# A change to a kernel

A Trainium2 kernel in raw Bass. Each change is traced through the code before it is run; then its result is given, and at the end why.

## The inputs

From the reference program:

~~~python
kernel_name = 'mk_seq_preln_d1_jaxref_r8_c4ad2c'
~~~

The reference program's inputs, by name, type and shape:

~~~text
L0_attn_x: float32 [8, 512, 128]
L0_attn_Wq: float32 [128, 16, 64]
L0_attn_bq: float32 [16, 64]
L0_attn_Wk: float32 [128, 16, 64]
L0_attn_bk: float32 [16, 64]
L0_attn_Wv: float32 [128, 16, 64]
L0_attn_bv: float32 [16, 64]
L0_attn_Wo: float32 [16, 64, 128]
L0_attn_bo: float32 [128]
L0_attn_gamma: float32 [128]
L0_attn_beta: float32 [128]
L0_ffn_router_w: float32 [64, 128]
L0_ffn_e_bias: float32 [64]
L0_ffn_Wg: float32 [64, 128, 64]
L0_ffn_Wu: float32 [64, 128, 64]
L0_ffn_Wd: float32 [64, 64, 128]
L0_ffn_SWg: float32 [128, 128]
L0_ffn_SWu: float32 [128, 128]
L0_ffn_SWd: float32 [128, 128]
~~~

## The kernel

This version passes the check below. Parts that the changes do not touch are left out, as marked.

~~~python
from contextlib import ExitStack
import concourse.bass as bass
from concourse import mybir
P = 128
F32 = mybir.dt.float32
F16 = mybir.dt.float16
BF16 = mybir.dt.bfloat16
ALU = mybir.AluOpType
ACT = mybir.ActivationFunctionType
AX = mybir.AxisListType
B, S, D = 8, 512, 128
H, K = 16, 64
HP = H // 2
PAIRS = B * HP
QT = S // P
TOK = B * S
NT = TOK // P
E, G, TOPG, TOPK = 64, 8, 4, 8
# ... lines 19 to 58 left out
def layer(nc, x, Wq, bq, Wk, bk, Wv, bv, Wo, bo, gamma, beta, router_w, e_bias,
          Wg, Wu, Wd, SWg, SWu, SWd, out):
    with ExitStack() as ctx:
        def sem(name):
            return ctx.enter_context(nc.semaphore(name))
        ARENA = 53200
        arena = ctx.enter_context(nc.sbuf_tensor("arena", [P, ARENA], F32))
        top = [0]
        def take(words, at=None):
            if at is None:
                at = top[0]
                top[0] += words
                assert top[0] <= ARENA, top[0]
            return arena[:, at:at + words]
        def f16(ap):
            return ap.bitcast(F16)
        xn = take(NT * D).rearrange("p (t d) -> p t d", t=NT)
        xT_hi_at, xT_lo_at = top[0], top[0] + TOK // 2
# ... lines 77 to 87 left out
        wq_hi, wq_lo, wk_hi, wk_lo, wv_hi, wv_lo = (
# ... lines 89 to 99 left out
        numlo_at = top[0]
# ... lines 101 to 111 left out
        raw_q, raw_k = (take(H * K, num_at + i * H * K) for i in range(2))
# ... lines 113 to 117 left out
        stat = take(8 * NT).rearrange("p (k t) -> p k t", k=8)
# ... lines 119 to 145 left out
        xin.append(tiles4(take(S)))
        for ring in (fT_hi, fT_lo):
            ring.append(f16(take(S // 2)))
        top[0] = stack_at + 2 * 2 * 4 * S // 2
        coef_rows.append(take(S)[0:E, :])
        prod = take(2 * S).rearrange("p (r q) -> p r q", r=2)
        hid = take(6 * S, num_at).rearrange("p (r q) -> p r q", r=6)
        hid_hi, hid_lo = (f16(take(6 * S // 2)).rearrange("p (r q) -> p r q", r=6) for _ in range(2))
        ysb = take(S)
        assert top[0] <= stack_at + 4 * 2 * 4 * S // 2 + 2 * 4 * S // 2
        coef_hbm = [nc.dram_tensor(f"coef_rows{i}", (E, S), F32, kind="Internal").ap() for i in range(2)]
        bank = [ctx.enter_context(nc.psum_tensor(f"bank{i}", [P, 1024], F32)) for i in range(4)]
        ps8 = [bank[i // 2][:, (i % 2) * 512:(i % 2) * 512 + 512] for i in range(8)]
        ps_st = [ps8[0], ps8[1], ps8[2]]
        ps_ctx = ps8[3]
        ps_proj = ps8[6]
        ps_turn = ps8[7]
        ps_gate = [ps8[4], ps8[0], ps8[1]]
# ... lines 164 to 170 stand in the diff
        w_in = [sem("w_in0"), sem("w_in1")]
        w_hi_done = sem("w_hi_done")
        w_split = sem("w_split")
        dve_step = sem("dve_step")
        act_step = sem("act_step")
        bv_spread = sem("bv_spread")
        a_norm = sem("a_norm")
        a_shift = sem("a_shift")
# ... lines 179 to 184 left out
        a_rstd = sem("a_rstd")
        qk_proj = sem("qk_proj")
        qk_hi = sem("qk_hi")
        qk_lo = sem("qk_lo")
# ... lines 189 to 193 left out
        max_done = sem("max_done")
# ... lines 195 to 199 left out
        exp_done = sem("exp_done")
# ... lines 201 to 245 left out
        def bank_c(m):
            return ps_turn
# ... lines 248 to 251 left out
        def work(m):
            return work_0 if m == 0 else work_n
        def x2(m):
            return xn[:, m * QT:(m + 1) * QT, :]
        def sfc(m):
            return tiles4(halves(xf)[0] if m == 0 else sfc_n)
# ... lines 258 to 268 stand in the diff
            for p, s in pieces:
                run(p, p % HP, p // HP, (s,))
        def wait(eng, s, value):
            if isinstance(value, int) and value <= 0:
                return
            eng.wait_ge(s, value)
        def upto(value, most):
            return min(value, most) if isinstance(value, int) else value
        def valid(pair, off=0):
            return not isinstance(pair, int) or 0 <= pair + off < PAIRS
        def steps(run, eng):
            for p in range(-3, FIRST):
                run(p, p % UNROLL, p // HP)
            with eng.Fori(0, (LOOP_END - FIRST) // UNROLL) as i:
                for u in range(UNROLL):
                    run(i * UNROLL + (FIRST + u), (FIRST + u) % UNROLL, i + (FIRST + u) // HP)
            for p in range(LOOP_END, PAIRS):
                run(p, p % UNROLL, p // HP)
        def batch_of(u, batch, off):
            return (u + off) % HP, batch + (u + off) // HP
        def blocks(eng, run):
            for n in range(B):
                run(n, n % 2, n == B - 1)
        block = ctx.enter_context(nc.Block())
        @block.sync
        def _(sp):
            xv = x.rearrange("b (t p) d -> p (b t) d", p=P)
            def vector(dst, src, done):
                with nc.allow_non_contiguous_dma(reason="small vectors"):
                    sp.dma_start(dst, src.rearrange("h k -> (h k)").rearrange("(n p) -> p n", p=P)).then_inc(done, 16)
            sp.dma_start(xn[:, 0:QT, :], xv[:, 0:QT, :]).then_inc(in_x0, 16)
            sp.dma_start(raw_q, Wq.rearrange("d h k -> d (h k)")).then_inc(in_qk, 16)
# ... lines 301 to 307 stand in the diff
                             Wo.rearrange("h k d -> (h k) d").rearrange("(n p) d -> p n d", p=P)).then_inc(in_vo, 16)
            def load_rest():
                vector(bv_c, bv, in_rest)
                for dst, src in ((gamma_b, gamma), (beta_b, beta), (bo_b, bo), (ebias_b, e_bias)):
                    sp.dma_start(dst, src.partition_broadcast(P)).then_inc(in_rest, 16)
# ... lines 313 to 318 stand in the diff
                return slice(n, n + 1) if isinstance(n, int) else bass.ds(n, 1)
            def load_x(m, r):
                sp.dma_start(xin[r], xb[rows(m)].rearrange("o p t d -> p (o t) d")).then_inc(x_in[r], 16)
            def turn(p, u):
                if valid(p, -2):
                    sp.wait_ge(ctx_lo, p - 2 + 1)
                    wait(sp, y_ps, p - 4 + 1)
                    for dst, src in ((ctxT_hi, ctx_h), (ctxT_lo, ctx_l)):
                        sp.dma_start_transpose(dst[:, u % 2, :].rearrange("p (t q) -> p t q", t=QT),
                                               src).then_inc(turned[u % 2], 16)
            def spread(r, k):
                for h in range(2):
                    sp.dma_start(coef_b[h * EXPERT:(h + 1) * EXPERT, (k - 1) % 4, :],
                                 coef_hbm[r][2 * k - 2 + h:2 * k - 1 + h, :].broadcast_to([EXPERT, S])
                                 ).then_inc(coef_in[(k - 1) % 4], 16)
            def run(p, u, batch):
                t = p + 3
                if p == ROUTE_0 - 1:
                    sp.wait_ge(scores_t, 8 * (p - 1))
                    load_x(0, 0)
                if valid(t):
                    wait(sp, scores_t, 8 * p)
                    r, z, odd = (u + 3) % 4, (u + 3) % 2, (u + 3) % 2
                    sp.wait_ge(qk_lo, 2 * t + 2)
                    for h in range(2):
                        a = flat[h * K:(h + 1) * K, z, :, :]
                        high, low = stack[0:K, r, h, :, :], stack[K:P, r, h, :, :]
                        if h == 0:
                            sp.dma_start(high[:, Q1:Q2 + 1, :], a[:, ZQH:ZQH + 1, :].broadcast_to([K, 2, S])).then_inc(stacked[odd], 16)
                            sp.dma_start(high[:, K1:K2 + 1, :], a[:, ZKH:ZKL + 1, :]).then_inc(stacked[odd], 16)
                            sp.dma_start(low[:, Q1:K1 + 1:2, :], a[:, ZQL:ZKH + 1:2, :]).then_inc(stacked[odd], 16)
# ... lines 350 to 359 stand in the diff
                    sp.wait_ge(scores_t, 8 * (PAIRS - 2))
                    sp.wait_ge(coef_out, 16)
                    for k in (1, 2):
                        spread(0, k)
                turn(p, u)
                w = p + 2
                if u % 2 == 0 and (not isinstance(w, int) or 0 <= w < PAIRS):
                    v, vb = batch_of(u, batch, 2)
                    tile, r = vb * (HP // 2) + v // 2 + 1, (v // 2 + 1) % 2
                    wait(sp, w_split, tile - 1)
                    j = tile - 1
                    e2 = slice(2 * j, 2 * j + 2) if isinstance(j, int) else bass.ds(j * 2, 2)
                    for n, src in enumerate((Wg, Wu)):
                        sp.dma_start(w_raw[:, r, n, :].rearrange("p (e i) -> p e i", e=2),
                                     src[e2].rearrange("e h i -> h e i")).then_inc(w_in[r], 16)
                    sp.dma_start(w_raw[:, r, 2, :], Wd[e2].rearrange("e i h -> (e i) h")).then_inc(w_in[r], 16)
            for p in range(-3, PAIRS):
                run(p, p % HP, p // HP)
            def send(n, r):
                sp.wait_ge(out_ready, n + 1)
                sp.dma_start(ov[rows(n)].rearrange("o p t d -> p (o t) d"), x2(n)).then_inc(out_sent, 16)
            def run_block(n, r, last):
                if n > 0:
                    sp.wait_ge(coef_sb, n + 1)
                    sp.dma_start(coef_hbm[r], coef_rows[r]).then_inc(coef_out, 16)
                    sp.wait_ge(coef_out, n * 16 + 16)
                for k in range(1 if n > 0 else 3, TILES):
                    if k > 4:
                        sp.wait_ge(prod_done, n * TILES + (k - 3))
                    elif n > 0:
                        sp.wait_ge(prod_done, n * TILES + (k - 4))
# ... lines 391 to 400 left out
            blocks(sp, run_block)
            send(B - 1, (B - 1) % 2)
            sp.wait_ge(out_sent, 16 * B)
        @block.gpsimd
        def _(pool):
# ... lines 406 to 410 left out
            pool.memset(v_hi[:, :, :, :, K:K + 1], 1.0).then_inc(pool_const, 1)
            pool.memset(half_pow, -0.5).then_inc(pool_const, 1)
            pool.memset(half_pow_a, -0.5).then_inc(pool_const, 1)
            pool.wait_ge(pool_const, 6)
            pool.memset(negmax, 0.0).then_inc(negmax_zero, 1)
            def deviations(tiles, counted):
# ... lines 417 to 423 stand in the diff
            def constants():
                pool.memset(post_eps, POST_EPS).then_inc(pool_const, 1)
                pool.memset(ln_eps, LN_EPS).then_inc(pool_const, 1)
                pool.memset(minus_one, -1.0).then_inc(pool_const, 1)
                pool.wait_ge(pool_const, 9)
            def route(m, r, k):
                if k in (3, 8):
                    done = m * 2 + (1 if k == 3 else 2)
                    pool.wait_ge(c_var, QT * done)
                    pool.tensor_tensor(veps, mean_var[:, :, 1], post_eps if k == 3 else ln_eps, ALU.add).then_inc(rstd_pow, 1)
                    pool.tensor_tensor(nmean, mean_var[:, :, 0], minus_one, ALU.mult).then_inc(rstd_pow, 1)
                    pool.wait_ge(rstd_pow, 3 * done - 1)
                    pool.tensor_tensor(rstd, veps, half_pow, ALU.pow).then_inc(rstd_pow, 1)
                    pool.wait_ge(rstd_pow, 3 * done)
                    pool.tensor_tensor(shift, nmean, rstd, ALU.mult).then_inc(rstd_done, 1)
                if k == 5:
                    pool.wait_ge(scaled, m + 1)
                    pool.tensor_tensor(ya, ya, gamma_b.unsqueeze(1).broadcast_to([P, QT, D]), ALU.mult).then_inc(gained, 1)
# ... lines 442 to 453 left out
            def run(p, u, batch):
                def lo(s):
                    for h in range(2):
                        pool.wait_ge(exp_done, 8 * p + 2 * s + h + 1)
                        if s == 0 and h == 0:
                            wait(pool, ctx_ps, 2 * (p - 2) + 2)
# ... lines 460 to 462 left out
                def split_weights():
                    v, vb = batch_of(u - u % 2, batch, 2)
                    tile, half = vb * (HP // 2) + v // 2, vb * (HP // 4) + v // 4
                    dst = slice(tile, tile + 1) if isinstance(tile, int) else bass.ds(tile, 1)
                    raw = w_raw[:, v // 2 % 2:v // 2 % 2 + 1, :, :]
                    if u % 2 == 0:
                        pool.wait_ge(w_in[v // 2 % 2], (half + 1) * 48)
                        pool.wait_ge(pool_const, 6)
                        pool.tensor_copy(w_hi[:, dst, :, :], raw).then_inc(w_hi_done, 1)
                    else:
                        pool.wait_ge(w_hi_done, tile + 1)
                        pool.wait_ge(pool_const, 6)
                        pool.tensor_tensor(w_lo[:, dst, :, :], raw, w_hi[:, dst, :, :],
                                           ALU.subtract).then_inc(w_split, 1)
                for s in range(4):
                    if valid(p) and not (isinstance(p, int) and p == PAIRS - 1):
# ... lines 479 to 484 stand in the diff
                    split_weights()
            steps(run, pool)
            def tile(t, r):
                pool.wait_ge(hid_hi_done, t + 1)
                wait(pool, down_done, t - 5)
                for q in range(2):
                    at = slice(q * S // 2, (q + 1) * S // 2)
                    last = pool.tensor_tensor(hid_lo[:, r, at], hid[:, r, at], hid_hi[:, r, at], ALU.subtract)
                last.then_inc(hid_lo_done, 1)
            def run_block(n, r, last):
                for k in range(1, TILES if last else TILES + 1):
                    if not last:
                        for part in (POOL_N if n else POOL_1).get(k, ()):
# ... lines 498 to 502 left out
        def _(act):
            n_act = [0]
            def step(ins):
                ins.then_inc(act_step, 1)
                n_act[0] += 1
            act.wait_ge(pool_const, 3)
            step(nc.scalar.activation(ident16, ident, ACT.Copy))
            for r in range(4):
                for h in range(2):
# ... lines 512 to 536 stand in the diff
                                                    bias=stat[:, 7, at:at + 1], scale=stat[:, 1, at:at + 1])
                    if t == QT - 1:
                        last.then_inc(a_norm, 1)
# ... lines 540 to 545 stand in the diff
                    for t in ((0, 1) if k == 4 else (2, 3)):
                        last = nc.scalar.activation(ya[:, t, :], ya[:, t, :], ACT.Identity,
                                                    bias=shift[:, t:t + 1], scale=rstd[:, t:t + 1])
                    if k == 5:
                        last.then_inc(scaled, 1)
                if k in (9, 10):
                    act.wait_ge(rstd_done, m * 2 + 2)
                    for t in ((0, 1) if k == 9 else (2, 3)):
                        last = nc.scalar.activation(xf[:, t, :], x2(m)[:, t, :], ACT.Identity,
                                                    bias=shift[:, t:t + 1], scale=rstd[:, t:t + 1])
                    if k == 10:
                        last.then_inc(xf_done, 1)
                if k == 11:
                    act.wait_ge(tr_c, m + 1)
                    nc.scalar.activation(fT_hi[r], bank_c(m), ACT.Copy).then_inc(tr_c_hi, 1)
                if k == 14:
                    act.wait_ge(logits, m + 1)
                    rows = bank_c(m)[:, 0:QT * E].rearrange("p (t e) -> p t e", t=QT)
                    if m == 0:
                        nc.scalar.activation(scores(m), rows, ACT.Exp, scale=-1.0).then_inc(logit_exp, 1)
                    else:
                        nc.scalar.activation(scores(m), rows, ACT.Sigmoid).then_inc(sigm, 1)
                if k == 30:
                    act.wait_ge(coef_t, m + 1)
                    wait(act, coef_out, (m - 1) * 16)
                    nc.scalar.activation(coef_rows[r], bank_c(m)[0:E, :], ACT.Copy).then_inc(coef_sb, 1)
            def run(p, u, batch, slots=range(4)):
                t = p + 3
                def hi(which, n):
                    act.wait_ge(qk_proj, 2 * t + which + 1)
# ... lines 576 to 580 left out
                def exponential(j):
                    if not valid(p):
                        return
                    if j == 0:
                        wait(act, ctx_ps, 2 * (p - 2) + 2)
                    act.wait_ge(scores_t, 8 * p + j + 1)
                    nc.scalar.activation(num[:, u % 2, j // 2, j % 2, :], ps_st[ST_BANK[j]], ACT.Exp).then_inc(exp_done, 1)
                for s in slots:
                    if s == 0:
                        if isinstance(p, int) and p == 1:
                            act.wait_ge(dve_step, A_DONE)
# ... lines 592 to 595 left out
                    if s == 1:
                        exponential(2)
                        if valid(p, 1):
                            act.wait_ge(max_done, 4 * (p + 1) + 4)
                            wait(act, maxrow_ps, p)
                            if isinstance(p, int) and p < 1:
                                act.wait_ge(negmax_zero, 1)
                            nc.scalar.activation(negmax[:, :, K:K + 2], rmax[:, (u + 1) % 2, :, :], ACT.Copy,
                                                 bias=EXP_SHIFT / ROW_SCALE, scale=-1.0 / ROW_SCALE).then_inc(negmax_done, 1)
# ... lines 605 to 607 left out
                    if s == 2:
                        if valid(p, 1):
                            act.wait_ge(maxrow_ps, p + 1 + 1)
                            nc.scalar.activation(stack[K:K + 2, (u + 1) % 4, :, Q2, :],
                                                 ps_turn[K:K + 2, :].unsqueeze(1).broadcast_to([2, 2, S]),
                                                 ACT.Copy).then_inc(maxrow, 1)
                        exponential(4)
                        if valid(p, -2):
                            act.wait_ge(ctx_done, 2 * (p - 2) + 2)
                            wait(act, turned[(u + 1) % 2], 32 * ((p - 3) // 2 + 1) if isinstance(p, int)
                                 else batch * (HP // 2 * 32) + 32 * ((u - 3) // 2 + 1))
                            nc.scalar.activation(ctx_h, ctxn[:, u % 2, :, :].rearrange("p t c -> p (t c)"),
                                                 ACT.Copy).then_inc(ctx_hi, 1)
                        exponential(5)
                    if s == 3:
                        exponential(6)
                        if valid(p):
                            act.wait_ge(v_proj, p + 1)
                            wait(act, ctx_ps, 2 * (p - 2) + 2)
                            nc.scalar.activation(v_hi[:, u % 2, :, :, 0:K],
                                                 ps_proj.rearrange("p (t h c) -> p t h c", t=QT, h=2),
                                                 ACT.Copy).then_inc(v_hi_done, 1)
# ... lines 630 to 638 left out
            def hid_hi_tile(t, r):
                act.wait_ge(hid_done, t + 1)
                wait(act, down_done, t - 5)
                nc.scalar.activation(hid_hi[:, r, :], hid[:, r, :], ACT.Copy).then_inc(hid_hi_done, 1)
            def take_sum(n):
                act.wait_ge(down_done, (n + 1) * TILES)
                nc.scalar.activation(ysb, ps_down, ACT.Copy).then_inc(y_copied, 1)
            def run_block(n, r, last):
                for k in range(1, TILES if last else TILES + 1):
# ... lines 648 to 651 left out
                    if isinstance(n, int) and n == 0:
                        tail(run, ACT_TAIL.get(k, ()))
                    if not last:
                        for part in (ACT_N if n else ACT_1).get(k, ()):
# ... lines 656 to 661 left out
            take_sum(B - 1)
        @block.vector
        def _(dve):
            n_step = [0]
            def step(ins):
                ins.then_inc(dve_step, 1)
                n_step[0] += 1
                dve.wait_ge(dve_step, n_step[0])
            def step_no_wait(ins):
                ins.then_inc(dve_step, 1)
                n_step[0] += 1
            stats_a = take(NT * 6, numlo_at).rearrange("p (t k) -> p t k", k=6)
            def statistics(t0, t1):
                for t in range(t0, t1):
                    step_no_wait(nc.vector.bn_stats(stats_a[:, t, :], xn[:, t, :]))
            def variance(t0, t1, expected):
                dve.wait_ge(dve_step, n_step[0])
                m0, m1, c0, c1 = (stats_a[:, t0:t1, i] for i in (1, 4, 2, 5))
                st = stat[:, :, t0:t1]
                step_no_wait(nc.vector.tensor_tensor(st[:, 2, :], m0, m1, ALU.add))
                step_no_wait(nc.vector.tensor_tensor(st[:, 3, :], m0, m1, ALU.subtract))
                step(nc.vector.tensor_tensor(st[:, 4, :], c0, c1, ALU.add))
                step_no_wait(nc.vector.tensor_scalar(st[:, 0, :], st[:, 2, :], 0.5, None, ALU.mult))
                step(nc.vector.scalar_tensor_tensor(out=st[:, 5, :], in0=st[:, 3, :], scalar=0.25,
                                                    in1=st[:, 3, :], op0=ALU.mult, op1=ALU.mult))
                step(nc.vector.scalar_tensor_tensor(out=st[:, 2, :], in0=st[:, 4, :], scalar=1.0 / D,
                                                    in1=st[:, 5, :], op0=ALU.mult, op1=ALU.add))
                step(nc.vector.tensor_scalar(st[:, 6, :], st[:, 2, :], LN_EPS, None, ALU.add))
                assert n_step[0] == expected, (n_step[0], expected)
            dve.wait_ge(in_x0, 16)
            statistics(0, QT)
            variance(0, QT, A_VAR0)
            dve.wait_ge(a_rstd, 1)
            for t in range(QT):
                step_no_wait(nc.vector.tensor_scalar(xn[:, t, :], xn[:, t, :], stat[:, 0, t:t + 1],
                                                     stat[:, 1, t:t + 1], ALU.subtract, ALU.mult))
# ... lines 698 to 731 stand in the diff
                if (p, s) == (0, 3):
# ... lines 733 to 742 stand in the diff
            def route(m, r, k, part=None):
                def own(ins):
                    ins.then_inc(route_step, 1)
                    n_route[0] += 1
                def settled():
                    dve.wait_ge(route_step, n_route[0])
# ... lines 749 to 753 left out
                tiles = slice(some[0], some[-1] + 1)
# ... lines 755 to 758 left out
                if k == 1:
                    if isinstance(m, int) and m == 0:
                        dve.wait_ge(scores_t, 8 * ROUTE_0)
                        dve.wait_ge(y_added, HP)
# ... lines 763 to 773 left out
                if k == 12:
                    dve.wait_ge(tr_c_hi, m + 1)
                    at = slice(some[0] * P, (some[-1] + 1) * P)
# ... lines 777 to 788 left out
                n4, n2, n1 = QT * G * 4, QT * G * 2, QT * G
# ... lines 790 to 852 left out
                if k == 28:
                    nc.vector.tensor_tensor(sfc(m), sfc(m), share.unsqueeze(2).broadcast_to([P, QT, E]), ALU.mult).then_inc(coef, 1)
            def run(p, u, batch, slots=range(4)):
                t = p + 3
                def row_max(pair, up, q):
                    if not valid(pair):
                        return
                    if q == 0:
                        wait(dve, negmax_done, pair - 1)
                    dve.wait_ge(max_scores, 4 * pair + q + 1)
                    nc.vector.tensor_reduce(rmax[:, up % 2, q, :], max_bank(pair, q).rearrange("p (h k) -> p h k", h=2),
                                            AX.X, ALU.max).then_inc(max_done, 1)
                def low(which):
                    if not valid(t):
                        return
                    n = batch_of(u, batch, 3)[0]
                    dve.wait_ge(qk_hi, 2 * t + which + 1)
                    nc.vector.scalar_tensor_tensor(out=flat[:, (u + 3) % 2, (ZQL, ZKL)[which], :], in0=proj_bank(t, which),
                                                   scalar=(bq8, bk_c)[which][:, n:n + 1],
                                                   in1=flat[:, (u + 3) % 2, (ZQH, ZKH)[which], :],
                                                   op0=ALU.add, op1=ALU.subtract).then_inc(qk_lo, 1)
                def normalise(h):
# ... lines 875 to 878 left out
                    if h == 0:
                        wait(dve, ctx_lo, p - 2)
                    dve.wait_ge(ctx_ps, 2 * (p - 1) + h + 1)
                    nc.vector.reciprocal(rden[:, h, :], c[:, :, K]).then_inc(rden_done, 1)
                    dve.wait_ge(rden_done, 2 * (p - 1) + h + 1)
                    nc.vector.tensor_tensor(ctxn[:, o, :, h * K:(h + 1) * K], c[:, :, 0:K],
                                            rden[:, h, :].unsqueeze(2).broadcast_to([P, QT, K]),
                                            ALU.mult).then_inc(ctx_done, 1)
                for s in slots:
                    if s == 0:
                        row_max(p + 1, u + 1, 2)
                        if isinstance(p, int) and p < 0:
                            row_max(p + 1, u + 1, 3)
                        if valid(p, -4):
                            _, b = batch_of(u, batch, -4)
                            dve.wait_ge(y_ps, p - 4 + 1)
                            wait(dve, y_added, p - 4)
                            dst = xn[:, bass.ds(b * QT, QT), :] if not isinstance(b, int) else xn[:, b * QT:b * QT + QT, :]
                            nc.vector.tensor_tensor(dst, ps_turn.rearrange("p (t d) -> p t d", t=QT), dst,
                                                    ALU.add).then_inc(y_added, 1)
                        for k, part in block_0_at(DVE_0, p, EARLY):
                            route(0, 0, k, part)
                        low(0)
                        if not isinstance(p, int) or p >= 0:
# ... lines 903 to 911 stand in the diff
                            nc.vector.tensor_tensor(ctx_l, ctxn[:, u % 2, :, :].rearrange("p t c -> p (t c)"),
                                                    ctx_h, ALU.subtract).then_inc(ctx_lo, 1)
                    if s == 3:
                        normalise(1)
                        if valid(p):
                            dve.wait_ge(v_hi_done, p + 1)
                            nc.vector.tensor_tensor(v_lo[:, u % 2, :, :, :],
                                                    ps_proj.rearrange("p (t h c) -> p t h c", t=QT, h=2),
                                                    v_hi[:, u % 2, :, :, 0:K], ALU.subtract).then_inc(v_lo_done, 1)
                    if isinstance(p, int) and p < FIRST:
                        rest_of_a(p, s)
                    if isinstance(p, int) and p == PAIRS - 1:
                        for h in range(2):
# ... lines 925 to 927 left out
                            nc.vector.tensor_tensor(num_lo[:, u % 2, s, h, :], num[:, u % 2, s, h, :],
                                                    num_hi[:, u % 2, s, h, :, 1], ALU.subtract).then_inc(lo_dve, 1)
# ... lines 930 to 932 left out
            def tile(n, r, k):
# ... lines 934 to 937 left out
                if k > 0:
                    j = k - 1
                    dve.wait_ge(coef_in[j % 4], n * (EP // 4 * 32) + (j // 4 + 1) * 32)
                    nc.vector.tensor_tensor(prod[:, i % 2, :], coef_b[:, j % 4, :], ps_up[i % 3],
                                            ALU.mult).then_inc(prod_done, 1)
# ... lines 943 to 946 left out
                wait(dve, hid_lo_done, t - 5)
                nc.vector.tensor_tensor(hid[:, i % 6, :], prod[:, i % 2, :], ps_gate[i % 3],
                                        ALU.mult).then_inc(hid_done, 1)
# ... lines 950 to 953 left out
            def run_block(n, r, last):
# ... lines 955 to 959 left out
                for k in range(1, TILES if last else TILES + 1):
# ... lines 961 to 967 left out
                    if not last:
                        for part in (DVE_N if n else DVE_1).get(k, ()):
# ... lines 970 to 973 left out
            add_sum(B - 1, (B - 1) % 2)
        @block.tensor
        def _(pe):
# ... lines 977 to 980 left out
                mm(out_, a_hi, b_lo, False, False)
                return mm(out_, a_lo, b_hi, False, stop)
            def transposes(n):
                wait(pe, a_norm, n)
                for t in range(QT):
# ... lines 986 to 996 stand in the diff
                        last = mm(ps8[3][:, 0:D], bv_rows[:, n, :], raw_o[:, n * D:(n + 1) * D], n == 0, n == HP - 1)
                    last.then_inc(bias_done, 1)
                if (p, s) in TURN_AT:
                    wait(pe, y_added, p - 3)
                    transposes(TURN_AT[p, s])
            pe.wait_ge(pool_const, 2)
            pe.wait_ge(dve_step, XN_READY)
            transposes(0)
            pe.wait_ge(dve_step, Q_READY)
            pe.wait_ge(tr_a_lo, 1)
            def tokens(pair, off=0, n=S):
                at = pair // HP * S + off
                return xT_hi[:, at:at + n], xT_lo[:, at:at + n]
# ... lines 1010 to 1034 left out
            def gate_up(n, r, k):
# ... lines 1036 to 1038 left out
                if isinstance(n, int) and n == 0 and k == TILES - 1:
                    pe.wait_ge(w_split, TILES)
                wait(pe, hid_done, t - 2)
                product(ps_gate[i % 3], w_hi[:, k, 0, :], w_lo[:, k, 0, :], fT_hi[r], fT_lo[r]).then_inc(g_ps, 1)
                wait(pe, prod_done, t - 2)
                product(ps_up[i % 3], w_hi[:, k, 1, :], w_lo[:, k, 1, :], fT_hi[r], fT_lo[r]).then_inc(u_ps, 1)
            def run(p, u, batch, slots=range(4)):
                t = p + 3
                def maxima(pair, up, q0):
                    if not valid(pair):
                        return
                    if q0 == 0:
                        half = (p + 2) // 2 if isinstance(p, int) else batch * (HP // 2) + (u + 2) // 2
# ... lines 1052 to 1058 stand in the diff
                                pe.wait_ge(max_done, 4 * pair + (1 if q0 else 0))
                        else:
                            pe.wait_ge(max_done, 4 * pair + q0)
                        for h in range(2):
                            st = stack[h * K:(h + 1) * K, up % 4, h, :, :]
                            last = mm(max_bank(pair, q)[:, h * S:(h + 1) * S], st[:, Q1, q * P:(q + 1) * P], st[:, K1, :], True, True)
                        last.then_inc(max_scores, 1)
                def scores(j):
                    if not valid(p):
                        return
                    if j == 0:
                        pe.wait_ge(maxrow, p + 1)
                        wait(pe, exp_done, 8 * p)
                    elif j in (1, 2):
                        if valid(p, 1):
                            pe.wait_ge(max_done, 4 * (p + 1) + 3)
                        else:
                            pe.wait_ge(exp_done, 8 * p + j - 3)
                    elif j in (5, 6):
                        if valid(p, 2):
                            pe.wait_ge(max_done, 4 * (p + 2) + 1)
# ... lines 1080 to 1083 left out
                    ks, h = slice(j // 2 * P, (j // 2 + 1) * P), j % 2
                    o = ps_st[ST_BANK[j]]
                    st = stack[:, u % 4, h, :, :]
                    mm(o, st[:, K1, ks], st[:, Q1, :], True, False)
                    mm(o, st[0:K + 2, K2, ks], st[0:K + 2, Q2, :], False, True).then_inc(scores_t, 1)
                def project(which):
                    if not valid(t):
                        return
                    n, _ = batch_of(u, batch, 3)
# ... lines 1093 to 1103 stand in the diff
                    if not valid(p, -1):
                        return
                    h, q0, o = s // 2, 2 * (s % 2), (u + 1) % 2
                    if q0 == 0:
                        wait(pe, ctx_done, 2 * (p - 1) + h)
                    if s == 0:
                        pe.wait_ge(v_lo_done, p)
                    if p == 1 and s == 0:
                        pe.wait_ge(dve_step, A_DONE)
                    for k in range(QT):
# ... lines 1114 to 1118 left out
                        for q in (q0, q0 + 1):
                            qs = slice(q * P, (q + 1) * P)
# ... lines 1121 to 1126 left out
                for s in slots:
# ... lines 1128 to 1138 left out
                    if s == 2:
                        maxima(p + 2, u + 2, 0)
                        if valid(p, 1):
                            wait(pe, y_added, p - 4 + 1)
                            pe.wait_ge(negmax_done, p + 1 + 1)
                            if (p, 0) in TURN_AT:
                                pe.wait_ge(tr_a_lo, TURN_AT[p, 0] + 1)
# ... lines 1146 to 1155 left out
                    if s == 3:
                        scores(6)
                        if valid(p):
                            n, _ = batch_of(u, batch, 0)
                            if p == 0:
                                pe.wait_ge(dve_step, V_READY)
                            pe.wait_ge(qk_lo, upto(2 * t + 2, 2 * PAIRS))
# ... lines 1163 to 1168 left out
                        if valid(p, -3):
                            n, _ = batch_of(u, batch, -3)
                            wait(pe, y_added, p - 4 + 1)
# ... lines 1172 to 1184 left out
                    if (p, s) == (PAIRS - 1, 1):
                        pe.wait_ge(w_split, 1)
                        pe.wait_ge(max_done, 4 * PAIRS)
# ... lines 1188 to 1190 left out
            def down(n, r, k):
# ... lines 1192 to 1195 left out
                if k == 0:
                    wait(pe, y_copied, n)
# ... lines 1198 to 1206 left out
            def run_block(n, r, last):
                for k in range(1, TILES if last else TILES + 1):
# ... lines 1209 to 1211 left out
                    if isinstance(n, int) and n == 0:
                        tail(run, PE_TAIL.get(k, ()))
                    if not last:
                        for part in (PE_N if n else PE_1).get(k, ()):
# ... lines 1216 to 1219 left out
            for k in range(1, 5):
                if k == 2:
                    pe.wait_ge(v_lo_done, PAIRS)
                gate_up(0, 0, k)
                tail(run, PE_TAIL_UP.get(k, ()))
            pe.wait_ge(ctx_done, 2 * PAIRS)
            down(0, 0, 0)
            blocks(pe, run_block)
A_VAR0 = QT + 7
# ... lines 1229 to 1244 stand in the diff
    import numpy as np
    import concourse.bacc as bacc
    from concourse.bass_utils import run_bass_kernel_spmd
    nc = bacc.Bacc("TRN2", target_bir_lowering=False, num_devices=1)
    arrays, args = {}, []
    for name in ["L0_attn_" + n for n in _INS] + ["L0_ffn_" + n for n in _FFN]:
# ... lines 1251 to 1253 left out
    out = nc.dram_tensor("out_0", (B, S, D), F32, kind="ExternalOutput").ap()
# ... lines 1255 to 1257 left out
~~~

## The check

Each version is built for the chip and then run in the instruction-level simulator with its race detector on. The run must end, and the outputs must be finite and agree with the reference within bounds. A version can fail by a data race, a semaphore race, a deadlock, NaN or inf, wrong values, a read of memory that it has not written, or a refusal by the build. The simulator fills memory that was never written with NaN and refuses most reads of bytes that still belong to an earlier tile.

## Change 1, to the kernel above

~~~diff
--- before.py
+++ after.py
@@ -164,7 +164,7 @@
         ps_up = [ps8[5], ps8[2], ps8[6]]
         ps_down = ps8[3]
         in_x0 = sem("in_x0")
-        in_x = sem("in_x")
+        in_x = [sem("in_x_near"), sem("in_x_far")]
         in_qk = sem("in_qk")
         in_vo = sem("in_vo")
         in_rest = sem("in_rest")
@@ -258,11 +258,9 @@
         def scores(m):
             return tiles4(halves(xin[0])[0] if m == 0 else scores_n)
         def max_bank(pair, q):
-            if isinstance(pair, int) and pair == 0:
-                return (bank[0], bank[2], bank[1], bank[0])[q]
             return (bank[0], bank[2])[q % 2]
         def proj_bank(t, which):
-            return ps8[1] if isinstance(t, int) and (t, which) == (0, 1) else ps_proj
+            return {(0, 1): ps8[1], (1, 0): ps_turn, (1, 1): ps8[2]}.get((t, which), ps_proj) if isinstance(t, int) else ps_proj
         def block_0_at(parts, p, s):
             return parts.get((p, s), ()) if isinstance(p, int) else ()
         def tail(run, pieces):
@@ -301,7 +299,8 @@
             sp.dma_start(raw_k, Wk.rearrange("d h k -> d (h k)")).then_inc(in_qk, 16)
             vector(bq8, bq, in_qk)
             vector(bk_c, bk, in_qk)
-            sp.dma_start(xn[:, QT:, :], xv[:, QT:, :]).then_inc(in_x, 16)
+            def load_later_x(t0, t1, done):
+                sp.dma_start(xn[:, t0:t1, :], xv[:, t0:t1, :]).then_inc(done, 16)
             def load_vo():
                 sp.dma_start(raw_v, Wv.rearrange("d h k -> d (h k)")).then_inc(in_vo, 16)
                 sp.dma_start(raw_o.rearrange("p (n c) -> p n c", n=HP),
@@ -313,6 +312,8 @@
                 sp.dma_start(router_raw[0:E, :], router_w).then_inc(in_rest, 16)
                 for n, src in enumerate((SWg, SWu, SWd)):
                     sp.dma_start(w_raw[:, 0, n, :], src).then_inc(w_in[0], 16)
+            load_vo()
+            load_rest()
             xb = x.rearrange("b (t p) d -> b p t d", p=P)
             ov = out.rearrange("b (t p) d -> b p t d", p=P)
             def rows(n):
@@ -350,10 +351,10 @@
                         else:
                             sp.dma_start(high, a).then_inc(stacked[odd], 16)
                             sp.dma_start(low[:, Q1:K1 + 1:2, :], a[:, ZQH:ZKH + 1, :]).then_inc(stacked[odd], 16)
-                if p == -3:
-                    load_vo()
                 if p == -2:
-                    load_rest()
+                    load_later_x(QT, NT // 2, in_x[0])
+                if p == -1:
+                    load_later_x(NT // 2, NT, in_x[1])
                 if p == PAIRS - 1:
                     sp.wait_ge(coef_sb, 1)
                     sp.dma_start(coef_hbm[0], coef_rows[0]).then_inc(coef_out, 16)
@@ -417,7 +418,6 @@
                 pool.wait_ge(dve_step, counted)
                 pool.tensor_tensor(stat[:, 1, tiles], stat[:, 6, tiles], half_pow_a[:, tiles], ALU.pow).then_inc(a_rstd, 1)
             deviations(slice(0, QT), A_VAR0)
-            deviations(slice(QT, NT), A_VAR1)
             pool.wait_ge(in_rest, 6 * 16)
             for n in range(HP):
                 pool.tensor_copy(bv_rows[:, n, :], bv_c[:, n:n + 1].broadcast_to([P, P])).then_inc(bv_spread, 1)
@@ -479,6 +479,9 @@
                         lo(s)
                     if isinstance(p, int) and (p, s) == (ROUTE_0, 1):
                         constants()
+                    if s == 1 and isinstance(p, int) and (p + 1, 0) in TURN_AT:
+                        n = TURN_AT[p + 1, 0]
+                        deviations(slice(n * QT, (n + 1) * QT), A_VAR1)
                     for k in block_0_at(POOL_0, p, s):
                         route(0, 0, k)
                 if not isinstance(p, int) or -2 <= p - u % 2 < PAIRS:
@@ -512,25 +515,28 @@
                     step(nc.scalar.activation(stack[K:K + 2, r, h, K2, :], row_scale[K:K + 2, :], ACT.Copy,
                                               scale=ident[K:K + 2, K + h:K + h + 1]))
             act.wait_ge(in_qk, 4 * 16)
-            step(nc.scalar.activation(wq_hi, raw_q.rearrange("p (n c) -> p n c", n=HP), ACT.Copy, scale=K ** -0.5))
-            step(nc.scalar.activation(wk_hi, raw_k.rearrange("p (n c) -> p n c", n=HP), ACT.Copy))
+            def weights_qk_hi(n0, n1):
+                for dst, raw, scale in ((wq_hi, raw_q, K ** -0.5), (wk_hi, raw_k, 1.0)):
+                    step(nc.scalar.activation(dst[:, n0:n1, :], raw.rearrange("p (n c) -> p n c", n=HP)[:, n0:n1, :],
+                                              ACT.Copy, scale=scale))
+            weights_qk_hi(0, 2)
             assert n_act[0] == ACT_QK
             def hi_block(n):
                 act.wait_ge(tr_a, n + 1)
                 nc.scalar.activation(xT_hi[:, n * S:(n + 1) * S], ps_turn if n else ps8[0], ACT.Copy).then_inc(tr_a_hi, 1)
             def rest_of_a(p, s):
-                if (p, s) == (-1, 1):
+                if (p, s) == (-2, 1):
                     act.wait_ge(in_vo, 2 * 16)
                     step(nc.scalar.activation(wv_hi, raw_v.rearrange("p (n c) -> p n c", n=HP), ACT.Copy))
                     step(nc.scalar.activation(wo_hi, raw_o.rearrange("p (n c) -> p n c", n=HP), ACT.Copy))
                     assert n_act[0] == ACT_VO
-                if (p, s) == (0, 1):
+                if (p, s) == (-1, 0):
                     act.wait_ge(router_t, 1)
                     step(nc.scalar.activation(router_hi, ps8[3][:, 0:E], ACT.Copy))
                     assert n_act[0] == ACT_REST
                 if (p, s) in NORM_AT:
-                    act.wait_ge(a_shift, 1)
                     n, tiles = NORM_AT[p, s]
+                    act.wait_ge(a_shift, n)
                     for t in tiles:
                         at = n * QT + t
                         last = nc.scalar.activation(xn[:, at, :], xn[:, at, :], ACT.Identity,
@@ -540,6 +546,8 @@
                 if (p, s) in TURN_AT:
                     hi_block(TURN_AT[p, s])
             hi_block(0)
+            weights_qk_hi(2, HP)
+            assert n_act[0] == ACT_QK_ALL
             def route(m, r, k):
                 if k in (4, 5):
                     act.wait_ge(rstd_done, m * 2 + 1)
@@ -698,34 +706,39 @@
             assert n_step[0] == XN_READY, n_step[0]
             dve.wait_ge(in_qk, 4 * 16)
             step_no_wait(nc.vector.tensor_scalar(bq8, bq8, K ** -0.5, None, ALU.mult))
-            def weights_lo(dst, hi_, raw, scale=1.0):
+            def weights_lo(dst, hi_, raw, scale=1.0, n0=0, n1=HP):
                 step_no_wait(nc.vector.scalar_tensor_tensor(
-                    out=dst, in0=raw.rearrange("p (n c) -> p n c", n=HP), scalar=scale, in1=hi_,
-                    op0=ALU.mult, op1=ALU.subtract))
+                    out=dst[:, n0:n1, :], in0=raw.rearrange("p (n c) -> p n c", n=HP)[:, n0:n1, :], scalar=scale,
+                    in1=hi_[:, n0:n1, :], op0=ALU.mult, op1=ALU.subtract))
             def lo_block(n):
                 dve.wait_ge(tr_a_hi, n + 1)
                 nc.vector.tensor_tensor(xT_lo[:, n * S:(n + 1) * S], ps_turn if n else ps8[0], xT_hi[:, n * S:(n + 1) * S],
                                         ALU.subtract).then_inc(tr_a_lo, 1)
             dve.wait_ge(act_step, ACT_QK - 1)
-            weights_lo(wq_lo, wq_hi, raw_q, K ** -0.5)
+            weights_lo(wq_lo, wq_hi, raw_q, K ** -0.5, 0, 2)
             assert n_step[0] == Q_READY, n_step[0]
+            dve.wait_ge(act_step, ACT_QK)
+            weights_lo(wk_lo, wk_hi, raw_k, 1.0, 0, 2)
+            assert n_step[0] == QK_READY, n_step[0]
             lo_block(0)
-            dve.wait_ge(act_step, ACT_QK)
-            weights_lo(wk_lo, wk_hi, raw_k)
-            assert n_step[0] == QK_READY, n_step[0]
+            dve.wait_ge(act_step, ACT_QK_ALL - 1)
+            weights_lo(wq_lo, wq_hi, raw_q, K ** -0.5, 2, HP)
+            dve.wait_ge(act_step, ACT_QK_ALL)
+            weights_lo(wk_lo, wk_hi, raw_k, 1.0, 2, HP)
+            assert n_step[0] == W_READY, n_step[0]
             def rest_of_a(p, s):
                 if (p, s) in STATS_AT:
-                    dve.wait_ge(in_x, 16)
+                    dve.wait_ge(in_x[0 if STATS_AT[p, s][1] <= NT // 2 else 1], 16)
                     statistics(*STATS_AT[p, s])
+                if (p, s) == (2, 2):
+                    variance(QT, NT, A_VAR1)
                 if (p, s) == (-2, 1):
-                    variance(QT, NT, A_VAR1)
-                if (p, s) == (-1, 2):
-                    dve.wait_ge(act_step, ACT_VO)
+                    dve.wait_ge(act_step, ACT_VO - 1)
                     weights_lo(wv_lo, wv_hi, raw_v)
                     assert n_step[0] == V_READY, n_step[0]
-                if (p, s) == (-1, 3):
+                    dve.wait_ge(act_step, ACT_VO)
                     weights_lo(wo_lo, wo_hi, raw_o)
-                if (p, s) == (0, 2):
+                if (p, s) == (-1, 2):
                     dve.wait_ge(act_step, ACT_REST)
                     step_no_wait(nc.vector.tensor_tensor(router_lo, ps8[3][:, 0:E], router_hi, ALU.subtract))
                     assert n_step[0] == ROUTER_READY, n_step[0]
@@ -733,10 +746,12 @@
                     dve.wait_ge(bias_done, 1)
                     step_no_wait(nc.vector.tensor_tensor(attn_bias, ps8[3][:, 0:D], bo_b, ALU.add))
                     assert n_step[0] == A_DONE, n_step[0]
-                if (p, s) == (0, 3):
-                    dve.wait_ge(a_rstd, 2)
-                    nc.vector.scalar_tensor_tensor(out=stat[:, 7, QT:], in0=stat[:, 0, QT:], scalar=-1.0,
-                                                   in1=stat[:, 1, QT:], op0=ALU.mult, op1=ALU.mult).then_inc(a_shift, 1)
+                if s == 2 and (p + 1, 0) in TURN_AT:
+                    n = TURN_AT[p + 1, 0]
+                    at = slice(n * QT, (n + 1) * QT)
+                    dve.wait_ge(a_rstd, n + 1)
+                    nc.vector.scalar_tensor_tensor(out=stat[:, 7, at], in0=stat[:, 0, at], scalar=-1.0,
+                                                   in1=stat[:, 1, at], op0=ALU.mult, op1=ALU.mult).then_inc(a_shift, 1)
                 if (p, s) in TURN_AT:
                     lo_block(TURN_AT[p, s])
             n_route = [0]
@@ -903,9 +918,12 @@
                             row_max(p + 1, u + 1, 3)
                     if s == 1:
                         normalise(0)
+                        if isinstance(p, int) and p == -2:
+                            low(1)
                     if s == 2:
                         row_max(p + 2, u + 2, 0)
-                        low(1)
+                        if not isinstance(p, int) or p != -2:
+                            low(1)
                         row_max(p + 2, u + 2, 1)
                         if valid(p, -2):
                             dve.wait_ge(ctx_hi, p - 2 + 1)
@@ -986,11 +1004,10 @@
                     last = nc.tensor.transpose((ps_turn if n else ps8[0])[:, t * P:(t + 1) * P], xn[:, n * QT + t, :], ident)
                 last.then_inc(tr_a, 1)
             def rest_of_a(p, s):
-                if (p, s) == (0, 1):
+                if (p, s) == (-2, 3):
                     pe.wait_ge(in_rest, 6 * 16)
-                    pe.wait_ge(max_done, 3)
                     nc.tensor.transpose(ps8[3][:, 0:E], router_raw[0:E, :], ident[0:E, 0:E]).then_inc(router_t, 1)
-                if (p, s) == (0, 3):
+                if (p, s) == (-1, 3):
                     pe.wait_ge(dve_step, ROUTER_READY)
                     pe.wait_ge(bv_spread, HP)
                     for n in range(HP):
@@ -1052,7 +1069,7 @@
                         pe.wait_ge(stacked[up % 2], 80 * (half + 1))
                     for q in (q0, q0 + 1):
                         if pair == 0:
-                            wait(pe, max_done, q - 2)
+                            wait(pe, max_done, q - 1)
                         elif q == q0:
                             wait(pe, exp_done, 8 * p - 1 if q0 else 8 * p + 3)
                             if p <= 0:
@@ -1093,11 +1110,14 @@
                     wh, wl = ((wq_hi, wq_lo), (wk_hi, wk_lo))[which]
                     if which == 0:
                         wait(pe, v_lo_done, p)
-                        if not valid(p, -1):
-                            wait(pe, qk_lo, 2 * t)
+                        if t == 2:
+                            pe.wait_ge(qk_lo, 1)
+                            pe.wait_ge(dve_step, W_READY)
+                        elif t > 2 and not valid(p, -1):
+                            pe.wait_ge(qk_lo, 2 * t)
                     elif t == 0:
                         pe.wait_ge(dve_step, QK_READY)
-                    else:
+                    elif t > 1:
                         pe.wait_ge(qk_lo, 2 * t + 1)
                     product(proj_bank(t, which), wh[:, n, :], wl[:, n, :], *tokens(t)).then_inc(qk_proj, 1)
                 def context(s):
@@ -1229,16 +1249,18 @@
 XN_READY = A_VAR0 + QT
 Q_READY = XN_READY + 2
 QK_READY = XN_READY + 3
-A_VAR1 = QK_READY + NT - QT + 7
-V_READY = A_VAR1 + 1
-ROUTER_READY = A_VAR1 + 3
-A_DONE = A_VAR1 + 4
+W_READY = XN_READY + 5
+V_READY = W_READY + 1
+ROUTER_READY = W_READY + 3
+A_DONE = ROUTER_READY + 12 + 1
+A_VAR1 = A_DONE + 16 + 7
 ACT_QK = 1 + 8 + 2
-ACT_VO = ACT_QK + 2
-ACT_REST = ACT_QK + 3
-STATS_AT = {(-3, 2): (QT, 14), (-3, 3): (14, 20), (-2, 0): (20, 26), (-2, 1): (26, NT)}
-TURN_AT = {(n + n // 2 + 1, 0): n for n in range(1, B)}
-NORM_AT = {(n + n // 2, 3): (n, range(QT)) for n in range(1, B)}
+ACT_QK_ALL = ACT_QK + 2
+ACT_VO = ACT_QK_ALL + 2
+ACT_REST = ACT_VO + 1
+STATS_AT = {(0, 0): (QT, 10), (0, 2): (10, 16), (1, 0): (16, 22), (1, 2): (22, 27), (2, 0): (27, NT)}
+TURN_AT = {(4, 0): 1, (5, 0): 2, (6, 0): 3, (7, 0): 4, (9, 0): 5, (10, 0): 6, (11, 0): 7}
+NORM_AT = {(p - 1, 3): (n, range(QT)) for (p, _), n in TURN_AT.items()}
 _INS = ["x", "Wq", "bq", "Wk", "bk", "Wv", "bv", "Wo", "bo", "gamma", "beta"]
 _FFN = ["router_w", "e_bias", "Wg", "Wu", "Wd", "SWg", "SWu", "SWd"]
 def kernel(**inputs):
~~~

### Trace

1. Hunks in order.
 - `in_x` becomes two semaphores.
 - `max_bank` drops the pair 0 special case. `proj_bank` sends (1,0) to `ps_turn` and (1,1) to `ps8[2]`.
 - Sync queue: `load_vo` and `load_rest` move to the front. `xn` tiles 4–31 load in two parts at p = -2 and p = -1.
 - Pool: one deviation block of 28 tiles becomes seven of 4, each at s = 1 of the p before a turn.
 - Scalar: q/k high parts are split into n 0–1 and 2–7, wv/wo move to (-2,1), the router to (-1,0), and `a_shift` is waited per block.
 - Vector: low parts are split, `statistics` moves to p = 0..2, `variance(QT, NT)` to (2,2), and the shift is made per block. `low(1)` moves to s = 1 for p = -2.
 - Tensor: router transpose at (-2,3), bias at (-1,3), pair 0 max wait `q - 1`, new projection waits.
 - Constants follow.

2. Counts on `dve_step`. A_VAR0 = 4 + 7 = 11 and XN_READY = 15. `bq8` makes 16, wq low (0,2) makes 17 = Q_READY, wk low 18 = QK_READY, and the second pair 20 = W_READY. wv gives 21 = V_READY, wo 22, router 23 = W_READY + 3. The bias sits under the unchanged `if (p, s) == (0, 3):`. Before it come (0,0) with tiles 4–9 and (0,2) with 10–15, 12 steps, so 36 = A_DONE. Then 6 + 5 + 5 = 16 statistics and 7 variance steps give 59 = A_VAR1. Every assert holds.

3. Counts on `act_step`. 1 + 8 + 2 = 11, then 13, 15 and 16, which are ACT_QK, ACT_QK_ALL, ACT_VO and ACT_REST. These match.

4. Does pair 0 lose a PSUM order? Banks are now 0, 2, 0, 2. q = 2 waits `max_done` 1 and q = 3 waits 2, exactly the reduce of the previous occupant. `ps8[1]` held projection (0,1), read by `low(1)` at p = -3. The stack copies wait `qk_lo` 2 and the maxima wait `stacked`, so that read is over.

5. New projection banks. (1,0) in `ps_turn` is read by `low(0)` of p = -2. The next writer is the max-row product at p = -1, s = 2, behind `negmax_done` 1, which needs `max_done` 4. The vector queue emits the fourth pair 0 reduce at p = -1, after that read, and that queue is in order. (1,1) in `ps8[2]` is read by the moved `low(1)`; scores reach that bank in pair 0, after `maxrow`. For t = 2, `qk_lo` 1 frees `ps_proj` and W_READY covers n = 2. Closed.

6. `ps8[3]`: router transpose at (-2,3), read by scalar (-1,0) and vector (-1,2). The bias products wait ROUTER_READY. Context for p = 1 waits A_DONE. Removing the `max_done` wait goes with pair 0 no longer using `bank[1]`. Closed.

7. Later x loads. Stats ending at 10 and 16 use `in_x[0]`, tiles 4–15, both below or equal to NT // 2 = 16. The rest use `in_x[1]`, tiles 16–31. One transfer per semaphore, each waited at 16. Sound.

8. The per-block chain, n = 1: pool at (3,1) waits 59 and raises `a_rstd` to 2; vector at (3,2) waits 2 and raises `a_shift` to 1; scalar at (3,3) waits 1; transposes run at (4,0) behind `a_norm` 1. The last, n = 7, goes through (10,1), (10,2), (10,3), (11,0) with values 8, 7, 7. Block n is first projected at p = 8n - 3, hence 5 for n = 1, after its turn at 4. No cycle appears here.

9. Where do the statistics rest between p = 0 and (2,2)? `stats_a = take(NT * 6, numlo_at)` is untouched by the diff. It covers 32 × 6 = 192 words from `numlo_at`; tiles 4–31 occupy words 24–191. `take` with `at` reuses bytes and does not reserve them, so this is an overlay on whatever starts at `numlo_at`. The declaration after `numlo_at = top[0]` is left out, but the name and the writer in the last-pair branch, `num_lo[:, u % 2, s, h, :]`, indicate the low parts of the softmax numerators.

10. Who writes those bytes, and when? In the pool's `run`, `lo(s)` executes for every valid p below PAIRS - 1, beginning at p = 0, s = 0. It waits only `exp_done` 8p + 2s + h + 1, which is 1 at the first trip, and `wait(pool, ctx_ps, ...)` with value -2, which is skipped. Its store lines are left out; by the matching last-pair code, the target is `num_lo[:, 0, 0, 0, :]`. With 512 two-byte elements that is 256 words from the start of the buffer, covering all of words 24–191.

11. Was this safe before? The statistics ended at (-2,1), variance included, and `a_rstd` 2 preceded normal work. Pool itself waited A_VAR1 in `deviations(slice(QT, NT), A_VAR1)` before entering `steps`, so its first `lo` was ordered after the last read of `stats_a`. That wait is among the removed lines. Now pool meets A_VAR1 only at (3,1), after the `lo` of p = 0, 1 and 2.

12. Does another wait order them? Vector's (0,0) `bn_stats` waits `in_x[0]` and its own queue; pool's `lo(0)` waits scalar's exponentials. Neither names the other. Even a lucky order does not help: tiles 27–31 are written at (2,0) and all are read at (2,2), while pair 0's context reads that half of the low buffer, and pair 2, u % 2 = 0, writes it again. `bn_stats` would overwrite live low parts and `variance` would read low parts as statistics.

13. Remaining places. raw_q and raw_k lie at `num_at`; their last reads are counted by W_READY, which tensor waits at t = 2, before pair 0 scores and so before the first exponential. raw_v and raw_o are placed in lines left out; their reads end earlier than before. The split operands are plain SBUF slices on the same engines.

14. Weighing. Counts, PSUM moves and the turn chain close. The stretched life of `stats_a` over the numerator low buffer does not close: the ordering wait on pool is gone and nothing printed replaces it. The detector should meet unordered vector and pool accesses to the same SBUF bytes around p = 0, before any wrong value reaches an output. The reservation is the unprinted layout at `numlo_at`. The forecast is a data race.

Verdict before the run: it fails with a data race (chance of passing: 17 in 100).

### Result

The version failed with a data race.

~~~text
RaceCondition: Single-core race (core 0)
WRITE(arena) without proper synchronization with prior op WRITE(arena) which is Pool instruction #24, but this WRITE is only synchronized with Pool instructions through #21.
Prior Instruction I-1741 :  PL TensorTensor wait:S[exp_done]>=1 out=[dt.float16@arena_set+90312:[[106400, 128], [1, 512]]] in=[dt.float32@arena_set+36964:[[53200, 128], [1, 512]], dt.bfloat16@arena_set+73929:[[106400, 128], [2, 512]]] op=AluOpType.subtract 
Current Instruction I-8169 : DVE BNStats wait:S[in_x_near]>=16 out=[dt.float32@arena_set+45180:[[53200, 128], [1, 6]]] in=[dt.float32@arena_set+512:[[53200, 128], [1, 128]]]  update:S[dve_step]++1
~~~

## Trying a fix

Steps 9 to 12 found this. DVE's BNStats for tile 4 writes word 45180; Pool's f16 address 90312 is word 45156, the `numlo_at` base. Adding 24 reaches 45180. Statistics need storage outside live numerator bytes; dead `stat` rows 2 to 7 provide it without enlarging the arena.

~~~diff
--- before.py
+++ after.py
@@ -116,5 +116,5 @@
         bo_b = take(D, num_at + 7 * H * K + D)
         row_scale = take(S, num_at + 7 * H * K + 2 * D)
-        stat = take(8 * NT).rearrange("p (k t) -> p k t", k=8)
+        stat = take(8 * NT).rearrange("p (t k) -> p k t", k=8)
         half_pow_a = take(NT)
         post_eps, ln_eps, minus_one = (half_pow_a[:, i * QT:(i + 1) * QT] for i in range(3))
@@ -679,20 +679,19 @@
                 ins.then_inc(dve_step, 1)
                 n_step[0] += 1
-            stats_a = take(NT * 6, numlo_at).rearrange("p (t k) -> p t k", k=6)
             def statistics(t0, t1):
                 for t in range(t0, t1):
-                    step_no_wait(nc.vector.bn_stats(stats_a[:, t, :], xn[:, t, :]))
+                    step_no_wait(nc.vector.bn_stats(stat[:, 2:8, t], xn[:, t, :]))
             def variance(t0, t1, expected):
                 dve.wait_ge(dve_step, n_step[0])
-                m0, m1, c0, c1 = (stats_a[:, t0:t1, i] for i in (1, 4, 2, 5))
+                m0, m1, c0, c1 = (stat[:, i, t0:t1] for i in (3, 6, 4, 7))
                 st = stat[:, :, t0:t1]
                 step_no_wait(nc.vector.tensor_tensor(st[:, 2, :], m0, m1, ALU.add))
-                step_no_wait(nc.vector.tensor_tensor(st[:, 3, :], m0, m1, ALU.subtract))
+                step_no_wait(nc.vector.tensor_tensor(st[:, 5, :], m0, m1, ALU.subtract))
                 step(nc.vector.tensor_tensor(st[:, 4, :], c0, c1, ALU.add))
                 step_no_wait(nc.vector.tensor_scalar(st[:, 0, :], st[:, 2, :], 0.5, None, ALU.mult))
-                step(nc.vector.scalar_tensor_tensor(out=st[:, 5, :], in0=st[:, 3, :], scalar=0.25,
-                                                    in1=st[:, 3, :], op0=ALU.mult, op1=ALU.mult))
+                step(nc.vector.scalar_tensor_tensor(out=st[:, 3, :], in0=st[:, 5, :], scalar=0.25,
+                                                    in1=st[:, 5, :], op0=ALU.mult, op1=ALU.mult))
                 step(nc.vector.scalar_tensor_tensor(out=st[:, 2, :], in0=st[:, 4, :], scalar=1.0 / D,
-                                                    in1=st[:, 5, :], op0=ALU.mult, op1=ALU.add))
+                                                    in1=st[:, 3, :], op0=ALU.mult, op1=ALU.add))
                 step(nc.vector.tensor_scalar(st[:, 6, :], st[:, 2, :], LN_EPS, None, ALU.add))
                 assert n_step[0] == expected, (n_step[0], expected)
~~~

The six results stay contiguous in rows 2 to 7 of each tile, so Pool's numerator stores no longer touch them. `variance` puts the difference in the dead count row 5 and its square in row 3 once both means are read. No count or space total changes. Left-out uses of `stat`, its strided rows, and later faults hidden by this race remain the risks; success is more likely than not. Chance of passing: 74 in 100.

The patched version passed the check.

The pass confirms that the statistics now have storage free of the numerator stores: the patch cures the fault with no added wait, no arena growth and the change's schedule kept, though a chip run was not made. It gives up unit-step `stat` rows, which now step 8 words. The row swaps in `variance` were tested only together with the move, so neither is proven alone.

## Why change 1 failed

The rule, from the architecture page of the Trainium skill, is that engines are ordered only by semaphores, so uses of shared bytes by two engines, at least one of them a write, need an order made by waits. Before the change, pool's own wait for the finished variance, ahead of its main loop, kept the overlay safe; the change removed that wait and moved the statistics to p = 0 to 2, among the numerator stores. A chip would likely be harmed, since statistics and live low parts share bytes (not run).

The trace in hindsight. Steps 9 to 12 decided it. Step 12 is loose on time: `normalise(1)` at (1, 3) already waits `ctx_ps` 2, so by (2, 0) pair 0's context has ended. The tiles written there can meet only pair 2's stores, while those of (1, 0) can still meet pair 0's reads. The counts recompute: 36 for A_DONE, 59 for A_VAR1, 16 for ACT_REST. Steps 9 and 10 rested on a left-out buffer declaration and left-out store lines; the message settles the overlap. Step 5 leaned on the unprinted `ST_BANK`, and step 13 on unprinted places for `raw_v` and `raw_o`; the run of the patched version found no fault there in the simulator. Step 12's clobbering of values was not run. The trace named no second fault, and the patched version showed none.

To carry over. When a change delays uses of a buffer laid over another's bytes, find the other buffer's first writer and the wait that kept it back, and check that a wait still holds that writer until the last use.
